# A change to a kernel

A Trainium2 kernel in Tile. Each change is traced through the code before it is run; then its result is given, and at the end why.

## The inputs

From the reference program:

~~~python
kernel_name = 'mk_hybrid_d1_jaxref_r8_8fa387'
~~~

The reference program's inputs, by name, type and shape:

~~~text
L0_attn_a_x: float32 [32, 256, 128]
L0_attn_a_Wq: float32 [128, 128]
L0_attn_a_bq: float32 [128]
L0_attn_a_Wk: float32 [128, 128]
L0_attn_a_bk: float32 [128]
L0_attn_a_Wv: float32 [128, 128]
L0_attn_a_bv: float32 [128]
L0_attn_a_Wa: float32 [128, 1]
L0_attn_a_ba: float32 [1]
L0_attn_a_Wb: float32 [128, 1]
L0_attn_a_bb: float32 [1]
L0_attn_a_Wg: float32 [128, 128]
L0_attn_a_bg: float32 [128]
L0_attn_a_Wo: float32 [128, 128]
L0_attn_a_bo: float32 [128]
L0_attn_b_W_in: float32 [128, 772]
L0_attn_b_conv_w: float32 [512, 4]
L0_attn_b_conv_b: float32 [512]
L0_attn_b_dt_bias: float32 [4]
L0_attn_b_A_log: float32 [4]
L0_attn_b_D: float32 [4]
L0_attn_b_norm_w: float32 [256]
L0_attn_b_W_out: float32 [256, 128]
L0_ffn_w_gate: int32 [384, 128]
L0_ffn_w_up: int32 [384, 128]
L0_ffn_w_down: int32 [128, 384]
~~~

## The kernel

This version passes the check below. Parts that the changes do not touch are left out, as marked.

~~~python
import math
from contextlib import ExitStack
import numpy as np
import concourse.bass as bass
import concourse.tile as tile
from concourse import mybir
from concourse._compat import with_exitstack
F32 = mybir.dt.float32
I32 = mybir.dt.int32
F32R = mybir.dt.float32r
AF = mybir.ActivationFunctionType
ALU = mybir.AluOpType
AX = mybir.AxisListType
P = 128
SEQS = 2
NT = 2 * SEQS
TOK = NT * P
BLOCK = 16
NBLK = P // BLOCK
LEVELS = (16, 32, 64)
TABLES = {
    AF.Exp: ("exp",), AF.Ln: ("ln",), AF.Silu: ("silu",),
    AF.Tanh: ("exp", "silu"), AF.Square: ("exp", "ln", "silu"), AF.Abs: ("exp", "ln", "silu"),
}
class View:
    def __init__(self, buf, idx, steps, lanes=(0, P)):
        self.buf, self.idx, self.steps, self.lanes = buf, idx, steps, lanes
    @property
    def shape(self):
        return (P,) + self.idx.shape[1:]
    def __getitem__(self, key):
        key = key if isinstance(key, tuple) else (key,)
        at = key if self.buf.kind in "dg" else (slice(None),) + key[1:]
        return View(self.buf, self.idx[at], self.steps + [("get", key)], self.lanes)
    def via(self, f):
        return View(self.buf, self.idx, self.steps + [("via", f)], self.lanes)
    def part(self, lanes):
        f = lambda ap: ap[(lanes,) + (slice(None),) * (self.idx.ndim - 1)]
        return View(self.buf, self.idx, self.steps + [("via", f)], (lanes.start, lanes.stop))
    def rearrange(self, pattern, **sizes):
        return View(
            self.buf, _rearranged(self.idx, pattern, sizes), self.steps + [("rearrange", pattern, sizes)],
            self.lanes,
        )
    def bitcast(self, dtype):
        return View(self.buf, self.idx, self.steps + [("bitcast", dtype)], self.lanes)
    def to_broadcast(self, shape):
        idx = np.broadcast_to(self.idx, (1,) + tuple(shape[1:]))
        return View(self.buf, idx, self.steps + [("broadcast", list(shape))], self.lanes)
    def bits(self):
        m = np.zeros(self.buf.size, np.uint8)
        m[self.idx.reshape(-1)] = 1
        return int.from_bytes(np.packbits(m).tobytes(), "big")
    def real(self):
        ap = self.buf.tile
        for step in self.steps:
            if step[0] == "get":
                ap = ap[step[1]]
            elif step[0] == "via":
                ap = step[1](ap)
            elif step[0] == "rearrange":
                ap = ap.rearrange(step[1], **step[2])
            elif step[0] == "bitcast":
                ap = ap.bitcast(step[1])
            else:
                ap = ap.to_broadcast(step[1])
        return ap
# ... lines 68 to 96 left out
class Buf:
    def __init__(self, kind, shape, name):
        self.kind, self.dims, self.name = kind, tuple(shape), name
        self.size = math.prod(shape[1:])
        self.seen = []
        self.left = 0
        self.free_at = 0.0
        self.slot = self.tile = self.dtype = None
        self.sums = False
class Op:
    pass
def _count(x):
    return math.prod(x.shape[1:])
class Planner:
    SLOTS = {"ps": 8, "m": 56, "l": 10, "t": 12, "s": 64, "d": 6, "g": 6}
    SWITCH = 40000.0
    HOP, SLACK = 100.0, 50.0
    SPARE = {"ps": 0.5, "m": 3, "l": 0.5, "t": 1, "s": 2, "d": 0.5, "g": 0.5}
    LAST = 0.2
    SIZES = {"ps": 512, "m": 512, "l": 1024, "t": 64, "s": 32, "d": 512, "g": 8192}
    def __init__(self, tc, pools, period, window):
        self.tc, self.pools, self.period, self.window = tc, pools, period, window
        self.ops = []
        self.unit = self.loads = 0
        self.setup = True
    def buf(self, kind, shape, name):
        b = Buf(kind, shape, name)
        return View(b, np.arange(b.size).reshape((1,) + b.dims[1:]), [])
    def const(self, shape, name, dtype=F32):
        v = self.buf("c", shape, name)
        v.buf.dtype = dtype
        return v
    def add(self, eng, busy, late, emit, outs, ins, table=None, after=(), lock=False):
        op = Op()
        op.eng, op.busy, op.late, op.emit, op.table, op.lock = eng, busy, late, emit, table, lock
        op.unit, op.n = self.unit, len(self.ops)
        op.preds, op.succs, op.bufs = {p.n: p for p in after}, [], []
        for v, write in [(v, False) for v in ins] + [(v, True) for v in outs]:
            if not isinstance(v, View):
                continue
            bits = v.bits()
            for other, obits, lanes, owrite in v.buf.seen:
                if (
                    other is not op and (write or owrite) and bits & obits
                    and lanes[0] < v.lanes[1] and v.lanes[0] < lanes[1]
                ):
                    op.preds[other.n] = other
            assert self.setup or not write or v.buf.kind != "c"
            if self.setup or v.buf.kind != "c":
                v.buf.seen.append((op, bits, v.lanes, write))
            if v.buf.kind == "c" and v.buf.tile is None:
                v.buf.tile = self.pools["c"].tile(list(v.buf.dims), v.buf.dtype, tag=v.buf.name, name=v.buf.name)
            if v.buf.kind != "c" and v.buf not in op.bufs:
                op.bufs.append(v.buf)
        for p in op.preds.values():
            p.succs.append(op)
        self.ops.append(op)
        return op
    def matmul(self, out, lhsT, rhs, start, stop, passes=2):
        cols, n = _count(lhsT), _count(rhs)
        busy = passes * (max(2 * n, 2 * cols) / 2.4 + 4.5)
        def emit():
            self.tc.nc.tensor.matmul(real(out), lhsT=real(lhsT), rhs=real(rhs), start=start, stop=stop)
        b = out.buf
        after = [op for op, _, _, write in b.seen if write] if b.sums or not (start and stop) else []
        b.sums |= not (start and stop)
        self.add("PE", busy, 165, emit, [out], [lhsT, rhs], after=after)
    def transpose(self, out, in_, ident):
        def emit():
            self.tc.nc.tensor.transpose(real(out), real(in_), real(ident))
        self.add("PE", 109, 165, emit, [out], [in_, ident])
    def act(self, out, in_, func, bias=0.0, scale=1.0, accum=None):
        def emit():
            kw = {} if accum is None else {"accum_out": real(accum)}
            if func == AF.Copy:
                self.tc.nc.scalar.copy(real(out), real(in_))
            else:
                self.tc.nc.scalar.activation(real(out), real(in_), func, bias=real(bias), scale=real(scale), **kw)
        busy = _count(out) / 1.2 + (42 if in_.buf.kind == "ps" else 92)
        busy += 100 * sum(not isinstance(v, (int, float)) for v in (bias, scale)) + (95 if accum is not None else 0)
        self.add(
            "ACT", busy, 100, emit, [out] + ([] if accum is None else [accum]), [in_, bias, scale],
            TABLES.get(func),
        )
    def copy(self, out, in_):
        self.act(out, in_, AF.Copy)
    def vec(self, name, out, *args, ins=(), more=0, n=None, rate=0.96, **kw):
        def emit():
            getattr(self.tc.nc.vector, name)(real(out), *map(real, args), **{k: real(v) for k, v in kw.items()})
        busy = (_count(out) if n is None else n) / rate + 65 + more
        data = {"tensor_tensor": 2, "tensor_tensor_scan": 2, "scalar_tensor_tensor": 3, "tensor_scalar": 1}.get(name, 0)
        data = [v for i, v in enumerate(args[:data]) if (name, i) != ("scalar_tensor_tensor", 1)]
        lock = bool(data) and not any(isinstance(v, View) and v.buf.kind == "ps" for v in data)
        self.add("DVE", busy, 85, emit, [out], list(args) + list(kw.values()) + list(ins), lock=lock)
    def pool(self, name, out, *args, ins=(), cost=None, **kw):
        n = _count(out)
        if cost is None:
            cost = {
                "tensor_tensor": 1.66 * n + 149, "tensor_scalar": n + 260, "tensor_copy": n + 190, "memset": 0.97 * n + 60,
            }.get(name, n / 2 + 100)
        def emit():
            getattr(self.tc.nc.gpsimd, name)(real(out), *map(real, args), **{k: real(v) for k, v in kw.items()})
        lock = name == "tensor_tensor" and n > NT
        self.add("POOL", cost, 40, emit, [out], list(args) + list(kw.values()) + list(ins), lock=lock)
    def dma(self, out, in_, late=3500, queue="SP"):
        def emit():
            engine = self.tc.nc.sync if queue == "SP" else self.tc.nc.scalar
            engine.dma_start(out=real(out), in_=real(in_))
        self.add(queue, 450, late, emit, [out], [in_])
    def at(self, unit):
        late = max(0, unit - (self.units - 3))
        return (unit - late + late * self.LAST) * self.period
    def run(self):
        ops = self.ops
        self.units = 1 + ops[-1].unit
        for op in reversed(ops):
            op.tail = op.busy + op.late + 60 + max([s.tail for s in op.succs if s.unit == op.unit] + [0])
        longest = {}
        for op in ops:
            longest[op.unit] = max(longest.get(op.unit, 0), op.tail)
            for b in op.bufs:
                b.left += 1
        for op in ops:
            op.key = (self.at(op.unit) + longest[op.unit] - op.tail, op.n)
            op.wait, op.ready = len(op.preds), 0.0
        left = [0] * (1 + max(op.unit for op in ops))
        for op in ops:
            left[op.unit] += 1
        oldest = 0
        engines = ("PE", "DVE", "ACT", "POOL", "SP")
        free = dict.fromkeys(engines, 0.0)
        lock = 0.0
        cands = {e: [] for e in engines}
        slots = {k: [[0.0, i] for i in range(n)] for k, n in self.SLOTS.items()}
        table = "exp"
        for op in ops:
            if not op.wait:
                cands[op.eng].append(op)
        order = []
        while len(order) < len(ops):
            best = None
            for e in engines:
                rest = []
                for op in cands[e]:
                    if op.unit > oldest + self.window:
                        continue
                    t = max(free[e], op.ready, lock if op.lock else 0.0)
                    ok = True
                    for b in op.bufs:
                        if b.slot is None:
                            have = slots[b.kind]
                            if len(have) <= (op.unit - oldest) * self.SPARE[b.kind]:
                                ok = False
                                break
                            t = max(t, min(have)[0])
                    if ok:
                        rest.append((t, op))
                if not rest:
                    continue
                t0 = min(t for t, _ in rest)
                same = [(op.key, t, op) for t, op in rest if t <= t0 + 20]
                if e == "ACT" and table is not None:
                    same = [
                        ((k[0] + (self.SWITCH if op.table and table not in op.table else 0), k[1]), t, op)
                        for k, t, op in same
                    ]
                pick = min(same, key=lambda x: x[0])
                if best is None or pick[1] < best[0]:
                    best = (pick[1], pick[2])
            assert best is not None, "no op can be placed"
            t, op = best
            if op.eng == "ACT" and op.table and table not in op.table:
                t += 1300
                table = op.table[0]
                self.loads += 1
            for b in op.bufs:
                if b.slot is None:
                    have = slots[b.kind]
                    b.slot = min(have)
                    have.remove(b.slot)
            op.start, op.done = t, t + op.busy + op.late
            free[op.eng] = t + op.busy
            if op.lock:
                lock = max(lock, t + op.busy)
            cands[op.eng].remove(op)
            order.append(op)
            for s in op.succs:
                s.wait -= 1
                s.ready = max(s.ready, op.done + (self.HOP if s.eng != op.eng else 0 if s.eng == "PE" else 40))
                if not s.wait:
                    cands[s.eng].append(s)
            for b in op.bufs:
                b.left -= 1
                b.free_at = max(b.free_at, op.done + self.SLACK)
                if not b.left:
                    slots[b.kind].append([b.free_at, b.slot[1]])
            left[op.unit] -= 1
            while oldest < len(left) - 1 and not left[oldest]:
                oldest += 1
        self.span = max(op.done for op in ops)
        order.sort(key=lambda op: (op.start, op.n))
        with self.tc.manual_schedule():
            for op in order:
                for b in op.bufs:
                    if b.tile is None:
                        size = self.SIZES[b.kind]
                        flat = self.pools[b.kind].tile([1 if b.kind in "dg" else P, size], F32, tag=f"{b.kind}{b.slot[1]}", name=b.name)
                        b.tile = flat[:, : b.size]
                        if len(b.dims) > 2:
                            names = " ".join(f"d{i}" for i in range(1, len(b.dims)))
                            b.tile = b.tile.rearrange(
                                f"p ({names}) -> p {names}", **{f"d{i}": b.dims[i] for i in range(2, len(b.dims))}
                            )
                op.emit()
def real(x):
    return x.real() if isinstance(x, View) else x
@with_exitstack
def hybrid_block(ctx: ExitStack, tc: tile.TileContext, ins: dict, out: bass.AP):
# ... lines 315 to 319 left out
    NF = hid // P
    d_in = ins["L0_attn_b_W_out"].shape[0]
    NH = ins["L0_attn_b_A_log"].shape[0]
    HD = d_in // NH
    NB = ins["L0_attn_b_conv_w"].shape[0] // P
    KC = ins["L0_attn_b_conv_w"].shape[1]
    PADT = 2 * P + KC - 1
    const = ctx.enter_context(tc.tile_pool(name="const", bufs=1))
    work = ctx.enter_context(tc.tile_pool(name="work", bufs=1))
    dram = ctx.enter_context(tc.tile_pool(name="dram", bufs=1, space=bass.MemoryType.DRAM))
    psum = ctx.enter_context(tc.tile_pool(name="psum", bufs=1, space=bass.MemoryType.PSUM))
    pools = {"ps": psum, "m": work, "l": work, "t": work, "s": work, "d": dram, "g": dram, "c": const}
    pl = Planner(tc, pools, period=30000.0, window=5)
    vec, pool, act, copy, matmul = pl.vec, pl.pool, pl.act, pl.copy, pl.matmul
    def select(v, op, base, pattern, by, fill=0.0):
        pool(
            "affine_select", v, cost=290, in_=v, compare_op=op, fill=fill, base=base,
            pattern=pattern, channel_multiplier=by,
        )
    ident = pl.const([P, P], "ident")
    pool("memset", ident, 0.0)
    select(ident, ALU.not_equal, 0, [[-1, P]], 1, fill=1.0)
    le, gt = pl.const([P, P], "le"), pl.const([P, P], "gt")
    pool("memset", le, 1.0)
    select(le, ALU.is_ge, 0, [[1, P]], -1)
    pool("memset", gt, 1.0)
    select(gt, ALU.is_gt, 0, [[-1, P]], 1)
    ones = pl.const([P, 1], "ones")
    pool("memset", ones, 1.0)
    neg_half = pl.const([P, NT], "neg_half")
    pool("memset", neg_half, -0.5)
    blk = pl.const([P, NBLK, BLOCK], "blk")
    pool("memset", blk, 1.0)
    select(blk, ALU.is_ge, 0, [[-BLOCK, NBLK], [0, BLOCK]], 1)
    select(blk, ALU.is_ge, BLOCK - 1, [[BLOCK, NBLK], [0, BLOCK]], -1)
    eye = pl.const([P, BLOCK], "eye")
    vec("tensor_reduce", eye, ident.rearrange("p (b i) -> p i b", i=BLOCK), AX.X, ALU.add, n=P)
    mask_x = []
    for d in LEVELS:
        nb = P // (2 * d)
        m = pl.const([P, P], f"m_{d}")
        pool("memset", m, 0.0)
        v = m.rearrange("p (b h e) -> p b h e", h=2, e=d)[:, :, 1, :]
        pool("memset", v, 1.0)
        select(v, ALU.is_ge, 0, [[-2 * d, nb], [0, d]], 1)
        select(v, ALU.is_ge, d - 1, [[2 * d, nb], [0, d]], -1)
        mask_x.append(m.bitcast(I32)[:, None, :].to_broadcast([P, NT, P]))
    def load(name, shape, src, queue="SP"):
        t = pl.const(shape, name)
        pl.dma(t, src, queue=queue)
        return t
    def column(name, src, queue="SP"):
        return load(name, [P, 1], src[:, None], queue)
    def rows(name, src, queue="SP"):
        return load(name, [P, src.shape[0]], src.partition_broadcast(P), queue)
    def scaled(name, t, by):
        s = pl.const([P] + list(t.shape[1:]), name)
        pool("tensor_scalar", s, t, by, None, ALU.mult)
        return s
    A = "L0_attn_a_"
    wkab = pl.const([P, P + 2], "wkab")
    pl.dma(wkab[:, :P], ins[A + "Wk"], queue="ACT")
    pl.dma(wkab[:, P : P + 1], ins[A + "Wa"], queue="ACT")
    pl.dma(wkab[:, P + 1 :], ins[A + "Wb"], queue="ACT")
    bab = pl.const([P, 2], "bab")
    pl.dma(bab[:, :1], ins[A + "ba"].partition_broadcast(P), queue="ACT")
# ... lines 386 to 394 left out
    bo = rows("bo", ins[A + "bo"])
# ... lines 396 to 409 left out
    B = "L0_attn_b_"
# ... lines 411 to 426 left out
    pl.setup = False
    def bank(shape, name):
        return pl.buf("ps", shape, name)
    def big(shape, name):
        return pl.buf("m", shape, name)
    def small_(shape, name):
        return pl.buf("s", shape, name)
    def bc(t, n):
        return t[:, None, :].to_broadcast([P, n, t.shape[1]])
    def power_half(dst, src, mul, add):
        n = dst.shape[1]
        pool("tensor_scalar", dst, src, mul, add, ALU.mult, ALU.add, cost=277)
        pool("tensor_tensor", dst, dst, neg_half[:, :n], ALU.pow, cost=350 + 160 * n)
    def norm_t(x, n):
        st = small_([P, NT, 6], f"bn_{n}")
        mv = small_([P, NT, 2], f"mv_{n}")
        for j in range(NT):
            vec("bn_stats", st[:, j, :], n=P, in_=x[:, j, :])
        for j in range(NT):
            vec("bn_aggr", mv[:, j, :], in_=st[:, j, :])
        rstd = small_([P, NT], f"rstd_{n}")
        power_half(rstd, mv[:, :, 1], 1.0, 1e-5)
        xn = big([P, NT, P], f"xn_{n}")
        pt = bank([P, TOK], f"xT_ps_{n}")
        shift = small_([P, NT], f"shift_{n}")
        vec("scalar_tensor_tensor", shift, mv[:, :, 0], -1.0, rstd, ALU.mult, ALU.mult)
        for j in range(NT):
            at = slice(j, j + 1)
            act(xn[:, j, :], x[:, j, :], AF.Identity, bias=shift[:, at], scale=rstd[:, at])
        for j in range(NT):
            pl.transpose(pt[:, j * P : (j + 1) * P], xn[:, j, :], ident)
        xT = big([P, TOK], f"xT_{n}")
        copy(xT, pt)
        return xT
    def tile_of(t, j):
        return t[:, j * P : (j + 1) * P]
    def attention(g, x):
        n = f"a{g}"
        xT = norm_t(x, n)
        pool("tensor_tensor", x, x, bc(bo, NT), ALU.add, cost=1100)
        k = big([P, NT, P], f"k_{n}")
        ab = small_([P, NT, 2], f"ab_{n}")
        for i in range(NT // 2):
            pk = bank([P, 2, P + 2], f"pk_{n}_{i}")
            for c in range(2):
                matmul(pk[:, c, :], tile_of(xT, 2 * i + c), wkab, True, True)
            two = slice(2 * i, 2 * i + 2)
            vec("tensor_tensor", ab[:, two, :], pk[:, :, P:], bc(bab, 2), ALU.add)
            vec("tensor_tensor", k[:, two, :], pk[:, :, :P], bc(bk, 2), ALU.add)
        ab_f = ab.rearrange("p j o -> p (j o)")
        act(ab_f, ab_f, AF.Tanh, scale=0.5)
        pool("tensor_scalar", ab_f, ab_f, 0.5, 0.5, ALU.mult, ALU.add)
        beta = ab[:, :, 1:2]
        pool("memset", ab[0:1, 0::2, 0:1], 0.0)
        row = pl.buf("d", [1, TOK], f"row_{n}")
        pd = bank([P, P], f"pd_{n}")
        first = slice(0, NT)
# ... lines 484 to 531 left out
        pool(
            "tensor_tensor", s0[:, :, 2, :], bc(ident, SEQS),
            beta[:, 1::2, :].to_broadcast([P, SEQS, P]), ALU.mult,
        )
        for s in range(SEQS):
            e_s = e[:, s, :, :].rearrange("p b t -> p (b t)")
            s_s = s0[:, s, :, :].rearrange("p b t -> p (b t)")
            for to, d in ((slice(0, 2 * P), dec[:, s, :]), (slice(2 * P, 3 * P), dec[:, s, P:])):
                vec(
                    "tensor_tensor_scan", e_s[:, to], d, s_s[:, to], 0.0, ALU.mult, ALU.add,
                    rate=0.5,
                )
        neg = pl.buf("l", [P, 3, SEQS, P], f"neg_{n}")
        pk = bank([P, SEQS, 2, P], f"kk0_{n}")
        for s in range(SEQS):
            seq = slice(2 * s * P, (2 * s + 2) * P)
            matmul(pk[:, s, :, :].rearrange("p b t -> p (b t)"), tile_of(kT, 2 * s), kT[:, seq], True, True)
        for s in range(SEQS):
            vec("scalar_tensor_tensor", neg[:, 0::2, s, :], pk[:, s, :, :], -1.0, e[:, s, :2, :], ALU.mult, ALU.mult)
        pk = bank([P, SEQS, P], f"kk1_{n}")
        for s in range(SEQS):
            matmul(pk[:, s, :], tile_of(kT, 2 * s + 1), tile_of(kT, 2 * s + 1), True, True)
        vec("scalar_tensor_tensor", neg[:, 1, :, :], pk, -1.0, e[:, :, 2, :], ALU.mult, ALU.mult)
        diag = neg[:, :2, :, :].rearrange("p c s t -> p (c s) t")
        blocks = pl.buf("g", [1, NBLK * NT * BLOCK * BLOCK], f"blocks_{n}")
        for b in range(NBLK):
            at = slice(b * BLOCK, (b + 1) * BLOCK)
            pl.dma(
                blocks[0, :].rearrange("(b t j i) -> b j t i", b=NBLK, t=NT, i=BLOCK)[b, :, :, :],
                diag[:, :, at].part(at), late=5000,
            )
        rows_n = pl.buf("l", [P, NT, BLOCK, BLOCK], f"rows_{n}")
        spread = rows_n.rearrange("p t j i -> p (t j i)")
        for b in range(NBLK):
            at = slice(b * BLOCK, (b + 1) * BLOCK)
            size = NT * BLOCK * BLOCK
            pl.dma(
# ... lines 569 to 583 left out
        xi_f = xi.rearrange("p c s t -> p (c s) t")
        pool(
            "tensor_tensor", xi_f.rearrange("p t (b i) -> p t b i", b=NBLK),
            u[:, :, None, :].to_broadcast([P, NT, NBLK, BLOCK]),
            blk[:, None, :, :].to_broadcast([P, NT, NBLK, BLOCK]), ALU.mult, cost=1215,
        )
        for lv, d in enumerate(LEVELS):
            pt = bank([P, NT, P], f"pt_{n}_{d}")
            for j in range(NT):
                pl.transpose(pt[:, j, :], xi_f[:, j, :], ident)
            t = big([P, NT, P], f"t_{n}_{d}")
            copy(t, pt)
            p1 = bank([P, NT, P], f"p1_{n}_{d}")
            for j in range(NT):
                matmul(p1[:, j, :], diag[:, j, :], t[:, j, :], True, True)
            pm = big([P, NT, P], f"pm_{n}_{d}")
            copy(pm, p1)
            p3 = bank([P, NT, P], f"p3_{n}_{d}")
            for j in range(NT):
                matmul(p3[:, j, :], pm[:, j, :], xi_f[:, j, :], True, True)
            vec("copy_predicated", xi_f, mask_x[lv], p3, ins=(xi_f,))
        pr = pl.buf("l", [P, SEQS, 3, P], f"pr_{n}")
        pp = bank([P, SEQS, 2, P], f"wq0_{n}")
        for s in range(SEQS):
            matmul(
                pp[:, s, :, :].rearrange("p b t -> p (b t)"), xi[:, 0, s, :],
                vq[:, s, :, :].rearrange("p b t -> p (b t)"), True, True,
            )
        w01 = big([P, SEQS, P], f"w01_{n}")
# ... lines 613 to 615 left out
        for s in range(SEQS):
            matmul(pz[:, s, :], neg[:, 2, s, :], w01[:, s, :], True, False)
            matmul(pz[:, s, :], tile_of(vT, 2 * s + 1), tile_of(qT, 2 * s + 1), False, True)
        z1 = big([P, SEQS, P], f"z1_{n}")
        copy(z1, pz)
# ... lines 621 to 625 left out
        po = bank([P, NT, P], f"po_{n}")
# ... lines 627 to 634 left out
        py = bank([P, NT, P], f"py_{n}")
# ... lines 636 to 640 left out
    def ffn(g, x, which, name):
        n = f"{which}{g}"
        xT = norm_t(x, n)
        hT = []
        for f in range(NF):
            pg = bank([P, TOK], f"fg_{n}_{f}")
            matmul(pg, wgT[:, f, :], xT, True, True)
            pu = bank([P, TOK], f"fu_{n}_{f}")
            matmul(pu, wuT[:, f, :], xT, True, True)
            th = big([P, TOK], f"fth_{n}_{f}")
            act(th, pg, AF.Silu)
            h = big([P, TOK], f"hT_{n}_{f}")
            vec("tensor_tensor", h, th, pu, ALU.mult)
            hT.append(h)
        y = big([P, NT, P], f"{name}_{g}")
        py = bank([P, NT, P], f"fy_{n}")
        for j in range(NT):
            for f in range(NF):
                matmul(py[:, j, :], tile_of(hT[f], j), wdT[:, f, :], f == 0, f == NF - 1)
        vec("tensor_tensor", y, py, x, ALU.add)
        return y
    def ssd(g, x):
# ... lines 663 to 666 left out
        for j in range(NT):
# ... lines 668 to 670 left out
            act(zs[j // 2][:, j % 2, :], pz[:, :d_in], AF.Silu)
        sp = small_([P, NT, NH], f"sp_{n}")
        act(sp, z, AF.Abs)
        act(sp, sp, AF.Exp, scale=-1.0)
        act(sp, sp, AF.Ln, bias=ones[:, 0:1])
        dt = small_([P, NT, NH], f"dt_{n}")
        vec("scalar_tensor_tensor", dt, z, 0.0, sp, ALU.max, ALU.add)
        dA = small_([P, NT, NH], f"dA_{n}")
        pool("tensor_tensor", dA, dt, bc(neg_a, NT), ALU.mult, cost=295)
        pe = bank([P, 2, SEQS, NH], f"pe_{n}")
        matmul(pe[:, 0], gt, dA[:, 0::2, :], True, True)
        matmul(pe[:, 1], le, dA[:, 1::2, :], True, True)
        ee = small_([P, 2, SEQS, NH], f"ee_{n}")
        act(ee, pe, AF.Exp)
        f0 = small_([P, SEQS, NH], f"f0_{n}")
        pool("tensor_tensor", f0, dt[:, 0::2, :], ee[:, 0], ALU.mult, cost=285)
        sc = []
        for b in range(NB):
            pc = bank([P, SEQS, 2 * P], f"pc_{n}_{b}")
            pc_f = pc.rearrange("p s t -> p (s t)")
            matmul(pc_f, w_in[:, b * P : (b + 1) * P], xT, True, True)
            y = big([P, SEQS, 2 * P], f"cy_{n}_{b}")
            y_f = y.rearrange("p s t -> p (s t)")
            act(y_f, pc_f, AF.Identity, bias=cb[:, b, :], scale=cw[:, b, KC - 1 : KC])
            for k in range(1, KC):
                vec(
                    "scalar_tensor_tensor", y[:, :, k:], pc[:, :, : 2 * P - k],
                    cw[:, b, KC - 1 - k : KC - k], y[:, :, k:], ALU.mult, ALU.add, more=60,
                )
            o = big([P, TOK], f"sc_{n}_{b}")
            act(o, y_f, AF.Silu)
            sc.append(o)
        bT, cT = sc[d_in // P], sc[d_in // P + 1]
        x3 = big([P, NT, P], f"x3_{g}")
        d4 = d_skip[:, None, :, None].to_broadcast([P, 2, NH, HD])
        for s in range(SEQS):
            js = slice(2 * s, 2 * s + 2)
            pt = bank([P, 2, d_in], f"xt_ps_{n}_{s}")
            for c in range(2):
                for b in range(d_in // P):
                    pl.transpose(pt[:, c, b * P : (b + 1) * P], tile_of(sc[b], 2 * s + c), ident)
            xt = big([P, 2, NH, HD], f"xt_{n}_{s}")
            xd = big([P, 2, NH, HD], f"xd_{n}_{s}")
            xe = big([P, NH, HD], f"xe_{n}_{s}")
            copy(xt.rearrange("p c h q -> p c (h q)"), pt)
            pool("tensor_tensor", xd, xt, dt[:, js, :, None].to_broadcast([P, 2, NH, HD]), ALU.mult)
            pool("tensor_tensor", xe, xt[:, 0], f0[:, s, :, None].to_broadcast([P, NH, HD]), ALU.mult)
            pb = bank([P, 3, P], f"cb_ps_{n}_{s}")
            for k, (i, j) in enumerate(((0, 0), (1, 1), (0, 1))):
                matmul(pb[:, k, :], tile_of(bT, 2 * s + i), tile_of(cT, 2 * s + j), True, True)
            bc_ = big([P, 3, P], f"cb_{n}_{s}")
            vec("tensor_tensor", bc_[:, :2, :], pb[:, :2, :], bc(le, 2), ALU.mult)
            copy(bc_[:, 2, :], pb[:, 2, :])
            y = big([P, 2, d_in], f"sy_{n}_{s}")
            pool("tensor_tensor", y.rearrange("p c (h q) -> p c h q", q=HD), xt, d4, ALU.mult)
            py = bank([P, 2, d_in], f"sy_ps_{n}_{s}")
            for c in range(2):
                j = 2 * s + c
                rr = big([P, NH, P], f"rr_{n}_{j}")
                pool(
                    "tensor_tensor", rr, dA[:, j, :, None].to_broadcast([P, NH, P]), bc(le, NH),
                    ALU.mult,
                )
                ps = bank([P, NH, P], f"pl_{n}_{j}")
                matmul(ps, gt, rr, True, True)
                m = big([P, NH, P], f"sm_{n}_{j}")
                act(ps, ps, AF.Exp)
                vec(
                    "tensor_tensor", m, ps, bc_[:, c : c + 1, :].to_broadcast([P, NH, P]), ALU.mult
                )
                for h in range(NH):
                    matmul(py[:, c, h * HD : (h + 1) * HD], m[:, h, :], xd[:, c, h, :], True, True)
            vec("tensor_tensor", y, py, y, ALU.add)
            pf = bank([P, NH, HD], f"pf_{n}_{s}")
            matmul(pf, bc_[:, 2, :], xe, True, True)
            yo = big([P, NH, HD], f"yo_{n}_{s}")
            vec("tensor_tensor", yo, pf, ee[:, 1, s, :, None].to_broadcast([P, NH, HD]), ALU.mult)
            pool(
                "tensor_tensor", y[:, 1, :], y[:, 1, :], yo.rearrange("p h q -> p (h q)"), ALU.add,
                cost=700,
            )
            gz = big([P, 2, d_in], f"gz_{n}_{s}")
            vec("tensor_tensor", gz, y, zs[s], ALU.mult)
            rs = small_([P, 2], f"rs_{n}_{s}")
            for c in range(2):
                act(y[:, c, :], gz[:, c, :], AF.Square, accum=rs[:, c : c + 1])
# ... lines 757 to 759 left out
                for b in range(d_in // P):
                    pl.transpose(pt[:, b, c, :], gz[:, c, b * P : (b + 1) * P], ident)
            gT = big([P, d_in // P, 2, P], f"gT_{n}_{s}")
            copy(gT, pt)
            po = bank([P, 2, P], f"so_{n}_{s}")
            for c in range(2):
                j = 2 * s + c
                for b in range(d_in // P):
                    matmul(po[:, c, :], gT[:, b, c, :], w_out[:, b, :], b == 0, b == d_in // P - 1)
                vec(
                    "scalar_tensor_tensor", x3[:, j, :], po[:, c, :], rs[:, c : c + 1], x[:, j, :],
                    ALU.mult, ALU.add, more=60,
                )
        return x3
    for g in range(n_units):
        pl.unit = g
        rows_of = slice(g * SEQS, (g + 1) * SEQS)
        x0 = big([P, NT, P], f"x0_{g}")
        pl.dma(x0, x_in[rows_of].rearrange("s (c p) d -> p (s c) d", p=P))
        x1 = attention(g, x0)
        x2 = ffn(g, x1, "f", "x2")
        x3 = ssd(g, x2)
        x4 = ffn(g, x3, "h", "x4")
        pl.dma(out[rows_of].rearrange("s (c p) d -> p (s c) d", p=P), x4)
    pl.run()
_INS = [
    "L0_attn_a_x", "L0_attn_a_Wq", "L0_attn_a_bq", "L0_attn_a_Wk", "L0_attn_a_bk",
    "L0_attn_a_Wv", "L0_attn_a_bv", "L0_attn_a_Wa", "L0_attn_a_ba", "L0_attn_a_Wb",
    "L0_attn_a_bb", "L0_attn_a_Wg", "L0_attn_a_bg", "L0_attn_a_Wo", "L0_attn_a_bo",
# ... lines 789 to 792 left out
def kernel(**inputs):
    import numpy as _np
    import concourse.bacc as _bacc
    import concourse.tile as _tile
    from concourse import mybir as _mybir
    from concourse.bass_utils import run_bass_kernel_spmd as _run
    nc = _bacc.Bacc("TRN2", target_bir_lowering=False, num_devices=1)
    arrays, aps = {}, {}
    for name in _INS:
        a = _np.ascontiguousarray(inputs[name])
        arrays[f"in_{name}_dram"] = a
        aps[name] = nc.dram_tensor(
            f"in_{name}_dram", a.shape, _mybir.dt.from_np(a.dtype), kind="ExternalInput"
        ).ap()
    shape = arrays["in_L0_attn_a_x_dram"].shape
    out = nc.dram_tensor("out_0_dram", shape, F32, kind="ExternalOutput").ap()
# ... lines 809 to 813 left out
~~~

## The check

Each version is built for the chip and then run in the instruction-level simulator with its race detector on. The run must end, and the outputs must be finite and agree with the reference within bounds. A version can fail by a data race, a semaphore race, a deadlock, NaN or inf, wrong values, a read of memory that it has not written, or a refusal by the build. The simulator fills memory that was never written with NaN and refuses most reads of bytes that still belong to an earlier tile. Tile gives a tile its slot at its first write; tiles of one tag take their slots in the order in which the code first writes them, while other ready work may be reordered; a deadlock over slots is found when the kernel is built.

## Change 1, to the kernel above

~~~diff
--- before.py
+++ after.py
@@ -7,7 +7,7 @@
 from concourse._compat import with_exitstack
 F32 = mybir.dt.float32
 I32 = mybir.dt.int32
-F32R = mybir.dt.float32r
+BF16 = mybir.dt.bfloat16
 AF = mybir.ActivationFunctionType
 ALU = mybir.AluOpType
 AX = mybir.AxisListType
@@ -30,7 +30,7 @@
         return (P,) + self.idx.shape[1:]
     def __getitem__(self, key):
         key = key if isinstance(key, tuple) else (key,)
-        at = key if self.buf.kind in "dg" else (slice(None),) + key[1:]
+        at = key if self.buf.kind in "dge" else (slice(None),) + key[1:]
         return View(self.buf, self.idx[at], self.steps + [("get", key)], self.lanes)
     def via(self, f):
         return View(self.buf, self.idx, self.steps + [("via", f)], self.lanes)
@@ -108,12 +108,13 @@
 def _count(x):
     return math.prod(x.shape[1:])
 class Planner:
-    SLOTS = {"ps": 8, "m": 56, "l": 10, "t": 12, "s": 64, "d": 6, "g": 6}
+    SLOTS = {"ps": 8, "m": 56, "l": 10, "t": 12, "s": 64, "d": 6, "g": 6, "b": 3, "e": 4}
     SWITCH = 40000.0
     HOP, SLACK = 100.0, 50.0
-    SPARE = {"ps": 0.5, "m": 3, "l": 0.5, "t": 1, "s": 2, "d": 0.5, "g": 0.5}
+    SPARE = {"ps": 0.5, "m": 3, "l": 0.5, "t": 1, "s": 2, "d": 0.5, "g": 0.5, "b": 0.5, "e": 0.5}
     LAST = 0.2
-    SIZES = {"ps": 512, "m": 512, "l": 1024, "t": 64, "s": 32, "d": 512, "g": 8192}
+    HALF = "be"
+    SIZES = {"ps": 512, "m": 512, "l": 1024, "t": 64, "s": 32, "d": 512, "g": 8192, "b": 384, "e": 12288}
     def __init__(self, tc, pools, period, window):
         self.tc, self.pools, self.period, self.window = tc, pools, period, window
         self.ops = []
@@ -122,9 +123,9 @@
     def buf(self, kind, shape, name):
         b = Buf(kind, shape, name)
         return View(b, np.arange(b.size).reshape((1,) + b.dims[1:]), [])
-    def const(self, shape, name, dtype=F32):
+    def const(self, shape, name, dtype=F32, again=False):
         v = self.buf("c", shape, name)
-        v.buf.dtype = dtype
+        v.buf.dtype, v.buf.again = dtype, again
         return v
     def add(self, eng, busy, late, emit, outs, ins, table=None, after=(), lock=False):
         op = Op()
@@ -141,8 +142,9 @@
                     and lanes[0] < v.lanes[1] and v.lanes[0] < lanes[1]
                 ):
                     op.preds[other.n] = other
-            assert self.setup or not write or v.buf.kind != "c"
-            if self.setup or v.buf.kind != "c":
+            kept = v.buf.kind == "c" and not v.buf.again
+            assert self.setup or not (kept and write)
+            if self.setup or not kept:
                 v.buf.seen.append((op, bits, v.lanes, write))
             if v.buf.kind == "c" and v.buf.tile is None:
                 v.buf.tile = self.pools["c"].tile(list(v.buf.dims), v.buf.dtype, tag=v.buf.name, name=v.buf.name)
@@ -152,9 +154,9 @@
             p.succs.append(op)
         self.ops.append(op)
         return op
-    def matmul(self, out, lhsT, rhs, start, stop, passes=2):
+    def matmul(self, out, lhsT, rhs, start, stop, passes=2, cost=None):
         cols, n = _count(lhsT), _count(rhs)
-        busy = passes * (max(2 * n, 2 * cols) / 2.4 + 4.5)
+        busy = passes * (max(2 * n, 2 * cols) / 2.4 + 4.5) if cost is None else cost
         def emit():
             self.tc.nc.tensor.matmul(real(out), lhsT=real(lhsT), rhs=real(rhs), start=start, stop=stop)
         b = out.buf
@@ -300,7 +302,7 @@
                 for b in op.bufs:
                     if b.tile is None:
                         size = self.SIZES[b.kind]
-                        flat = self.pools[b.kind].tile([1 if b.kind in "dg" else P, size], F32, tag=f"{b.kind}{b.slot[1]}", name=b.name)
+                        flat = self.pools[b.kind].tile([1 if b.kind in "dge" else P, size], BF16 if b.kind in self.HALF else F32, tag=f"{b.kind}{b.slot[1]}", name=b.name)
                         b.tile = flat[:, : b.size]
                         if len(b.dims) > 2:
                             names = " ".join(f"d{i}" for i in range(1, len(b.dims)))
@@ -328,7 +330,7 @@
     work = ctx.enter_context(tc.tile_pool(name="work", bufs=1))
     dram = ctx.enter_context(tc.tile_pool(name="dram", bufs=1, space=bass.MemoryType.DRAM))
     psum = ctx.enter_context(tc.tile_pool(name="psum", bufs=1, space=bass.MemoryType.PSUM))
-    pools = {"ps": psum, "m": work, "l": work, "t": work, "s": work, "d": dram, "g": dram, "c": const}
+    pools = {"ps": psum, "m": work, "l": work, "t": work, "s": work, "d": dram, "g": dram, "b": work, "e": dram, "c": const}
     pl = Planner(tc, pools, period=30000.0, window=5)
     vec, pool, act, copy, matmul = pl.vec, pl.pool, pl.act, pl.copy, pl.matmul
     def select(v, op, base, pattern, by, fill=0.0):
@@ -364,6 +366,21 @@
         select(v, ALU.is_ge, 0, [[-2 * d, nb], [0, d]], 1)
         select(v, ALU.is_ge, d - 1, [[2 * d, nb], [0, d]], -1)
         mask_x.append(m.bitcast(I32)[:, None, :].to_broadcast([P, NT, P]))
+    parts = 2 * NH * 3
+    sums_s, sums_t = [], []
+    heads = pl.buf("m", [P, NH, P], "heads")
+    more = pl.buf("m", [P, NH, P], "more_heads")
+    for i, v in enumerate((heads, more)):
+        pool("memset", v, 1.0)
+        select(v, ALU.is_ge, -parts // 2 * i, [[-3, NH], [0, P]], 1)
+        select(v, ALU.is_ge, parts // 2 * i + 2, [[3, NH], [0, P]], -1)
+    pool("tensor_tensor", heads, heads, more, ALU.add)
+    for i in range(2):
+        sums_s.append(pl.const([P, NT, P], f"sums_s{i}", BF16, again=True))
+        sums_t.append(pl.const([P, NH, NT, P], f"sums_t{i}", BF16, again=True))
+        pool("memset", sums_s[i], -1.0)
+        for j in range(NT):
+            pool("tensor_copy", sums_t[i][:, :, j, :], heads)
     def load(name, shape, src, queue="SP"):
         t = pl.const(shape, name)
         pl.dma(t, src, queue=queue)
@@ -463,7 +480,7 @@
     def attention(g, x):
         n = f"a{g}"
         xT = norm_t(x, n)
-        pool("tensor_tensor", x, x, bc(bo, NT), ALU.add, cost=1100)
+        pool("tensor_tensor", x, x, bc(bo, NT), ALU.add, cost=1225)
         k = big([P, NT, P], f"k_{n}")
         ab = small_([P, NT, 2], f"ab_{n}")
         for i in range(NT // 2):
@@ -547,7 +564,10 @@
             seq = slice(2 * s * P, (2 * s + 2) * P)
             matmul(pk[:, s, :, :].rearrange("p b t -> p (b t)"), tile_of(kT, 2 * s), kT[:, seq], True, True)
         for s in range(SEQS):
-            vec("scalar_tensor_tensor", neg[:, 0::2, s, :], pk[:, s, :, :], -1.0, e[:, s, :2, :], ALU.mult, ALU.mult)
+            vec(
+                "scalar_tensor_tensor", neg[:, 0::2, s, :], pk[:, s, :, :], -1.0, e[:, s, :2, :],
+                ALU.mult, ALU.mult, ins=(pk,),
+            )
         pk = bank([P, SEQS, P], f"kk1_{n}")
         for s in range(SEQS):
             matmul(pk[:, s, :], tile_of(kT, 2 * s + 1), tile_of(kT, 2 * s + 1), True, True)
@@ -601,7 +621,7 @@
             p3 = bank([P, NT, P], f"p3_{n}_{d}")
             for j in range(NT):
                 matmul(p3[:, j, :], pm[:, j, :], xi_f[:, j, :], True, True)
-            vec("copy_predicated", xi_f, mask_x[lv], p3, ins=(xi_f,))
+            vec("copy_predicated", xi_f, mask_x[lv], p3, ins=(xi_f,), more=17)
         pr = pl.buf("l", [P, SEQS, 3, P], f"pr_{n}")
         pp = bank([P, SEQS, 2, P], f"wq0_{n}")
         for s in range(SEQS):
@@ -684,6 +704,36 @@
         act(ee, pe, AF.Exp)
         f0 = small_([P, SEQS, NH], f"f0_{n}")
         pool("tensor_tensor", f0, dt[:, 0::2, :], ee[:, 0], ALU.mult, cost=285)
+        grid = small_([P, 2, NH, NT], f"grid_{n}")
+        a, b = (grid[:, i, :, :].via(lambda v: v.rearrange("p h j -> p j h")) for i in range(2))
+        low, magic = -104.0, 24576.0
+        vec("tensor_scalar", b, dA, low, magic, ALU.max, ALU.add)
+        vec("tensor_scalar", a, b, -magic, None, ALU.add)
+        vec("scalar_tensor_tensor", b, dA, low, a, ALU.max, ALU.subtract)
+        few = slice(0, 2 * NH * NT)
+        pc = bank([P, P], f"cs_{n}").part(few)
+        matmul(pc, grid.rearrange("p o h j -> p (o h j)"), le, True, True)
+        cut = pl.buf("b", [P, 3, P], f"cut_{n}").part(few)
+        vec("tensor_scalar", cut[:, 0, :], pc, -1.0, None, ALU.mult)
+        vec("scalar_tensor_tensor", pc, pc, -1.0, cut[:, 0, :], ALU.mult, ALU.subtract)
+        vec("tensor_copy", cut[:, 1, :], pc)
+        vec("tensor_tensor", cut[:, 2, :], pc, cut[:, 1, :], ALU.subtract)
+        rows_d = pl.buf("e", [1, 2 * NH * 3 * TOK], f"cuts_{n}")
+        for i in range(3):
+            pl.dma(
+                rows_d[0, :].rearrange("(q i j t) -> i q j t", i=3, j=NT, t=P)[i, :, :, :],
+                cut[:, i, :], late=3500,
+            )
+        s_rows, t_rows = sums_s[g % 2], sums_t[g % 2]
+        pl.dma(
+            s_rows.part(slice(0, parts)).rearrange("p j t -> p (j t)"),
+            rows_d[0, :].rearrange("(k t) -> k t", t=TOK), late=4000,
+        )
+        for o in range(2):
+            pl.dma(
+                t_rows.part(slice(parts + 3 * o, parts + 3 * o + 3)).rearrange("p h j t -> p h (j t)"),
+                rows_d[0, :].rearrange("(o h i t) -> o i h t", o=2, h=NH, i=3)[o, :, :, :], late=4000,
+            )
         sc = []
         for b in range(NB):
             pc = bank([P, SEQS, 2 * P], f"pc_{n}_{b}")
@@ -719,24 +769,23 @@
             for k, (i, j) in enumerate(((0, 0), (1, 1), (0, 1))):
                 matmul(pb[:, k, :], tile_of(bT, 2 * s + i), tile_of(cT, 2 * s + j), True, True)
             bc_ = big([P, 3, P], f"cb_{n}_{s}")
-            vec("tensor_tensor", bc_[:, :2, :], pb[:, :2, :], bc(le, 2), ALU.mult)
+            vec("tensor_tensor", bc_[:, :2, :], pb[:, :2, :], bc(le, 2), ALU.mult, ins=(pb,))
             copy(bc_[:, 2, :], pb[:, 2, :])
             y = big([P, 2, d_in], f"sy_{n}_{s}")
             pool("tensor_tensor", y.rearrange("p c (h q) -> p c h q", q=HD), xt, d4, ALU.mult)
             py = bank([P, 2, d_in], f"sy_ps_{n}_{s}")
             for c in range(2):
                 j = 2 * s + c
-                rr = big([P, NH, P], f"rr_{n}_{j}")
-                pool(
-                    "tensor_tensor", rr, dA[:, j, :, None].to_broadcast([P, NH, P]), bc(le, NH),
-                    ALU.mult,
+                ps = bank([P, NH, P], f"pl_{n}_{j}")
+                used = slice(0, parts + 6)
+                matmul(
+                    ps, s_rows.part(used)[:, j, :], t_rows.part(used)[:, :, j, :], True, True, cost=222,
                 )
-                ps = bank([P, NH, P], f"pl_{n}_{j}")
-                matmul(ps, gt, rr, True, True)
                 m = big([P, NH, P], f"sm_{n}_{j}")
                 act(ps, ps, AF.Exp)
                 vec(
-                    "tensor_tensor", m, ps, bc_[:, c : c + 1, :].to_broadcast([P, NH, P]), ALU.mult
+                    "scalar_tensor_tensor", m, ps, 1.0, bc_[:, c : c + 1, :].to_broadcast([P, NH, P]),
+                    ALU.min, ALU.mult,
                 )
                 for h in range(NH):
                     matmul(py[:, c, h * HD : (h + 1) * HD], m[:, h, :], xd[:, c, h, :], True, True)
@@ -763,12 +812,13 @@
             copy(gT, pt)
             po = bank([P, 2, P], f"so_{n}_{s}")
             for c in range(2):
-                j = 2 * s + c
                 for b in range(d_in // P):
                     matmul(po[:, c, :], gT[:, b, c, :], w_out[:, b, :], b == 0, b == d_in // P - 1)
+            for c in range(2):
+                j = 2 * s + c
                 vec(
                     "scalar_tensor_tensor", x3[:, j, :], po[:, c, :], rs[:, c : c + 1], x[:, j, :],
-                    ALU.mult, ALU.add, more=60,
+                    ALU.mult, ALU.add, more=60, ins=(po,),
                 )
         return x3
     for g in range(n_units):
~~~

### Trace

1. The hunks in order.
- `F32R` is replaced by `BF16`; no printed line uses `F32R`.
- `__getitem__`: kind test becomes `in "dge"`.
- New kinds: "b" (3 slots, 384 bf16, SBUF `work`), "e" (4 slots, 12288 bf16, DRAM).
- `const(..., again)`; `add` keeps recording accesses to `again` constants after setup.
- `matmul(cost=)`; `run` allocates kinds "b", "e" as BF16; `pools` extended.
- Setup: `heads`, `more` (kind "m", [P, NH, P]); `sums_s[i]` [P, 4, 128] bf16, `sums_t[i]` [P, NH, 4, 128] bf16.
- `attention`: two cost changes, `ins=(pk,)`.
- `ssd`: `grid`, bank `cs_`, `cut`, `rows_d`, six DMAs per unit; `ins=(pb,)`; `rr` removed, a bf16 matmul writes `ps`; `min(…,1.0)`; the `x3` loop is split, `ins=(po,)`.
- The deciding lines of `_rearranged`, the head of `ssd` and the end of `kernel` are left out.

2. Sizes. `ps` is [P, NH, P] inside 512 columns, so NH ≤ 4. `SIZES["e"]` = 12288 = 2·NH·3·512 matches NH = 4, and `grid` 2·4·4 = 32 fills `SIZES["s"]`. So `parts` = 24, `few` = 0..31, `used` = 0..29. `cut` needs 3·128 = 384, equal to its slot. `"ps" in "dge"` and `"ps" in "be"` are false, so banks stay fp32.

3. SBUF per partition. m 56·2048 = 114,688; l 10·4096 = 40,960; t 12·256 = 3,072; s 64·128 = 8,192; together 166,912. New: b 3·768 = 2,304; `sums_s` 2·1,024; `sums_t` 2·4,096; together 12,544, giving 179,456. Printed constants: ident, le, gt, blk, three masks 3,584, `wkab` 520, `bo` 512, small ones about 100. That is about 184,200. The Trainium skill, "SBUF — State Buffer", gives about 208 KiB usable, 212,992 bytes. About 28,000 bytes remain for weights whose loads are left out, so the total cannot be formed. This stays an open risk.

4. Masks. With the convention of `le` (keep where base + p·by + pattern ≥ 0): i = 0 keeps p − 3h ≥ 0 and 2 − p + 3h ≥ 0, rows 3h..3h+2. For i = 1, `-parts // 2 * 1` = −12 and base 14 keep rows 12+3h..14+3h. The sum is 1 where row k = o·12 + 3h + i belongs to head h, and 0 for rows ≥ 24. `heads` and `more` are fully written by `memset` before any read. `sums_s` is −1 everywhere, `sums_t` is fully written over j = 0..3, on GpSimd in SBUF only.

5. Split of `dA`. `via` leaves `idx` as [h, j], the bits cover the same half of `grid`, and the real view is [p, j, h] like `dA`. fp32 spacing at 24576 is 2^-9, so `a` is the clamped `dA` rounded to 2^-9 and `b` the remainder. Both halves are written before `matmul(pc, grid…, le)`. Its output is [32, 128]: row (o, h, j), column t holds the sum over s ≤ t. Sums of `a` reach at most 104·128 = 13,312 < 2^14 on a 2^-9 grid: 23 bits, representable in fp32.

6. Indexing after `part`. `cut[:, 0, :]` applies `ap[few, :, :]` then `[:, 0, :]`, giving [32, 128] from partition 0. `cut0` = bf16(−C); `pc` ← −C − cut0, one PSUM tensor input, fp32 written in place; `cut1` = bf16(pc); `cut2` = pc − cut1. Three 8-bit parts hold the 23 bits. All four are VectorE on one bank, chained by reads after writes. The last has one PSUM and one SBUF input; both start in quadrant 0.

7. DRAM layout. Offset = q·1536 + i·512 + j·128 + t with q = (o h) in 0..7. The destination for part i is [8, 4, 128], the source [32, 128] with partition (o h j): 4096 elements in the same order, but of different rank. Does the builder take unequal shapes? The Trainium skill does not say. The printed `blocks` DMA has equal shapes, so it gives no evidence; this is open. No cast occurs (bf16 both sides), so the SP queue is legal. Parts 0, 1, 2 cover all 12288 elements. The read `(k t)` gives [24, 512] with k = 3q + i, the row order of step 4. The read for `t_rows` gives [3, 4, 512] into partitions 24..26 (o = 0) and 27..29 (o = 1), dim 0 alone selecting partitions.

8. The product. `lhsT` is [30, 128], `rhs` [30, 4, 128] with runs of 128, N = 512, one bank, both starting at partition 0, both bf16. Rows 0..23 give −C_h[s]; rows 24..29 give (−1)·(−C_h[t]) = C_h[t]. The result C[t] − C[s] equals the old `gt`·`rr` sum over s < r ≤ t for t ≥ s. Rows 24..29 of `s_rows` are never overwritten and stay −1; rows 0..23 of `t_rows` stay the mask. The clamp at −104 alters only factors near e^-104. Accumulation rounding at cumulative size 10^3 would be about 10^-4 relative, smaller for smaller sums.

9. The other triangle. For t < s the old value was an empty sum, 0, and `Exp` gave 1. The new value is C[t] − C[s] = the sum of |dA| over t < r ≤ s, positive, over as many as 127 tokens. `act(ps, ps, AF.Exp)` runs on it with no mask or clamp in front. fp32 exp overflows above about 88.7, that is at a mean |dA| of 0.70 over the chunk (t = 0, s = 127). `dt` is a softplus, 0.69 at zero input, and `dA` = dt·`neg_a`, per head from `A_log`. The clamp `low = -104.0` is sized for large steps. The input values are not printed. If any head exceeds the bound, `ps` holds +inf after the activation. The next line takes `min(ps, 1.0)` and multiplies by `bc_`, which `le` zeroes there: min(inf, 1) = 1, 1·0 = 0. The final values are finite; the inf exists only in PSUM between the two instructions. The order min before mult closes the inf·0 NaN. The check asks for finite outputs, and the Trainium skill, "ScalarE: Activation LUTs", describes out-of-range inputs as clamped in the profile stage, without a fault. An inf on the way remains possible.

10. Reuse of `sums_*[g % 2]`. Unit 0 writes buffer 0, unit 1 buffer 1, unit 2 buffer 0 again. With `again=True`, `seen` records unit 0's four matmul reads (lanes 0..30); unit 2's DMA (lanes 0..24, write) overlaps them and follows them in emission order, where Tile draws the write-after-read wait. The setup writes are also in `seen`. `rows_d` reads wait on the three writes by overlapping bits.

11. Planner. `b` and `e` hold one buffer per unit; the `SPARE` test reserves slots for the oldest unit. `heads`, `more` take two of 56 "m" slots in unit 0 and are released. The removed `rr` block carried only waits on `dA` and `le`. `ins=(pk,)`, `(pb,)`, `(po,)` add predecessors only. In the split loop `po[:, 0]` completes its group before `po[:, 1]` starts, and the Trainium skill, "PSUM — Partial Sum Buffer", says `first_mm` clears bits, not data, so both halves survive.

12. Weighing. No fault is certain. Open are, in order met: SBUF space and the unequal-rank DMA at build, then overflow in `act(ps, ps, AF.Exp)`, likely for strong-decay heads. That is the riskiest new access; `ALU.min, ALU.mult` keeps it out of the outputs. The forecast is a pass, with an inf on the way as the nearest alternative.

Verdict before the run: it passes the check (chance of passing: 57 in 100).

### Result

The version produced NaN or inf.

~~~text
NonfiniteError: dt.float32@pl_s0_0_1907_set:[[512, 128], [1, 512]]_acted has 30420 nonfinite elements, 46.417236328125%
~~~

## Trying a fix

Step 9 found this fault: `pl_s0_0` is the bank of `act(ps, ps, AF.Exp)`, and 30420 of its 128·512 = 65536 elements are nonfinite, within the 4·8128 = 32512 having t < s. The exponent must be bounded before `Exp`; `ALU.min` afterwards is too late.

~~~diff
--- before.py
+++ after.py
@@ -783,4 +783,5 @@
                 )
                 m = big([P, NH, P], f"sm_{n}_{j}")
+                vec("tensor_scalar", ps, ps, 0.0, None, ALU.min)
                 act(ps, ps, AF.Exp)
                 vec(
~~~

For t ≥ s the exponent is a sum of nonpositive `dA`, so a minimum with 0 changes only rounding there; for t < s `Exp` gives 1, as before the change, and `le` removes it. The new VectorE pass has one fp32 PSUM input, writes in place and needs no slot. The build got past the open SBUF and DMA points. What remains is accuracy of the three-part split or a later fault that the stop hid. Chance of passing: 87 in 100.

The patched version passed the check.

The pass confirms that a minimum with 0 before `Exp` removes the nonfinite values and that no second fault showed; it does not prove the places of the 30420, and the patched version was not run on a chip. The patch removes the nonfinite activation result itself, with one more VectorE pass per bank, and leaves the later `ALU.min` redundant. "Nonpositive `dA`" rests on the left-out `neg_a`. A multiply of `ps` by `bc(le, NH)` before `Exp` could also serve.

## Why change 1 failed

The rule comes from the message: the simulator rejects a nonfinite activation result at once, so a bound counts only in front of `Exp`. Before the change `matmul(ps, gt, rr, True, True)` protected the line: `le` masked `rr`, and for t < s the sum was empty, so the exponent was 0.

On a chip likely only the checker objects (not run): `ALU.min, ALU.mult` caps the value at 1 and `bc_` is zero there.

The trace in hindsight. Step 9 found the overflow and its threshold, then discounted it: "The check asks for finite outputs". It assumed that a value living only in PSUM between two instructions is not examined, although the list of failures names NaN or inf without limiting it to the outputs. It also took the remark on clamped inputs in the Trainium skill, "ScalarE: Activation LUTs", as a sign that no fault follows; the same page says that exp overflows far positive, and a remark on the chip does not bind the check.

Step 12 called overflow "likely for strong-decay heads" and still forecast a pass on `ALU.min, ALU.mult`, which runs after the activation. The printed `low = -104.0` showed the size that the code allows: one step at the clamp already exceeds 88.7, and the triangle sums up to 127 steps. The input values themselves are not printed; the message shows that they reach the overflow.

The open points of steps 3 and 7, SBUF space and the DMA of unequal rank, were not faults: the failing version was built and reached the activation, and the patched version passed with both unchanged.

To carry over. When a masked sum feeding `Exp` is replaced by a difference of cumulative sums, bound the exponent on the triangle that is masked later against 88.7. A `min` or mask placed after the activation does not count, since the simulator checks the activation's own result.
